# A change to a kernel

A Trainium2 kernel in Tile for eight cores. Each change is traced through the code before it is run; then its result is given, and at the end why.

## The inputs

From the reference program:

~~~python
kernel_name = 'mk_seq_postln_d1_jaxref_r8_65a276'
~~~

The reference program's inputs, by name, type and shape, before any split over the cores:

~~~text
L0_attn_hidden: bfloat16 [8, 256, 128]
L0_attn_W_in: bfloat16 [128, 1028]
L0_attn_dt_bias: bfloat16 [4]
L0_attn_A_log: bfloat16 [4]
L0_attn_norm_weight: bfloat16 [256]
L0_attn_W_out: bfloat16 [256, 128]
L0_ffn_shared_w1: bfloat16 [128, 512]
L0_ffn_shared_b1: bfloat16 [512]
L0_ffn_shared_w2: bfloat16 [512, 128]
L0_ffn_shared_b2: bfloat16 [128]
L0_ffn_router_w: bfloat16 [128, 8]
L0_ffn_router_b: bfloat16 [8]
L0_ffn_exp_w1: bfloat16 [8, 128, 512]
L0_ffn_exp_b1: bfloat16 [8, 512]
L0_ffn_exp_w2: bfloat16 [8, 512, 128]
L0_ffn_exp_b2: bfloat16 [8, 128]
~~~

## The kernel

This version passes the check below.

~~~python
import ml_dtypes
import numpy as np
from concourse import mybir
BF = mybir.dt.bfloat16
F32 = mybir.dt.float32
I32 = mybir.dt.int32
ACT = mybir.ActivationFunctionType
ALU = mybir.AluOpType
ENG = mybir.EngineType
PI = float(np.pi)
def input_shard_spec():
    return {"L0_attn_hidden": (("core_a", "core_b", "hbm"), None, None)}
def kernel(tc, ins, outs):
    nc = tc.nc
    out = outs[0]
    g = lambda n: ins[n]
    hid, W_in = g("L0_attn_hidden"), g("L0_attn_W_in")
    PE, ACTE, DVE, POOL, SP = nc.tensor, nc.scalar, nc.vector, nc.gpsimd, nc.sync
    u = np.arange(128)
    tri_np = (u[:, None] <= u[None, :]).astype(np.float32)
    mask_np = np.where(u[None, :] < u[:, None], -1e30, 0.0)
    hsel_np = (u[:, None] // 32 == np.arange(4)[None, :]).astype(np.float32)
    cb_np = np.concatenate([tri_np, np.ones((128, 128)), mask_np, hsel_np], axis=1)
    invf = (1.0 / 10000.0 ** (np.arange(32, dtype=np.float32) / 32)) / (2 * np.pi)
    cf_np = np.tile(invf, 4)[:, None].astype(np.float32).view(ml_dtypes.bfloat16)
    cb_d = nc.inline_tensor(np.concatenate([cb_np.astype(ml_dtypes.bfloat16), cf_np], axis=1), name="cb_const")
    with (
        tc.sbuf_pool(name="w", bufs=1) as wp,
        tc.sbuf_pool(name="a", bufs=1) as ap,
        tc.sbuf_pool(name="hs", bufs=4) as hsp,
        tc.psum_pool(name="ps", bufs=1) as ps,
        tc.manual_schedule(engines={ENG.Activation, ENG.DVE, ENG.PE, ENG.Pool, ENG.SP}),
    ):
        TT, TS, STT = DVE.tensor_tensor, DVE.tensor_scalar, DVE.scalar_tensor_tensor
        act, mm = ACTE.activation, PE.matmul
        def T(shape, dt, name):
            return ap.tile(shape, dt, name=name)
        def W(shape, name):
            return wp.tile(shape, BF, name=name)
        def P(shape, dt, name, tag):
            return ps.tile(shape, dt, name=name, tag=tag)
        x = W([128, 2, 128], "x")
        SP.dma_start(out=x[:], in_=hid[0].rearrange("(c p) d -> p c d", p=128))
        cb = W([128, 390], "cb")
        win = W([128, 516], "win")
        win2 = W([128, 512], "win2")
        ACTE.dma_start(out=win[:], in_=W_in[:, 512:1028])
        SP.dma_start(out=win2[:], in_=W_in[:, 0:512])
        SP.dma_start(out=cb[:], in_=cb_d[:, :])
        ACTE.preload_act_table_set("natural_log_exp_and_others")
        identb = W([128, 128], "identb")
        POOL.memset(identb[:], 1.0)
        POOL.affine_select(out=identb[:], in_=identb[:], pattern=[[-1, 128]], compare_op=ALU.is_equal, fill=0.0, base=0, channel_multiplier=1)
        dtb = W([1, 4], "dtb")
        POOL.dma_start(out=dtb[:], in_=g("L0_attn_dt_bias")[None, :])
        alog = W([128, 4], "alog")
        POOL.dma_start(out=alog[:], in_=g("L0_attn_A_log")[None, :].to_broadcast([128, 4]))
        consts = {}
        for nm, v in (("mhalf", -0.5), ("halfpi", PI / 2), ("eps6", 1e-6), ("eps5", 1e-5)):
            t = wp.tile([128, 1], F32, name=nm)
            POOL.memset(t[:], v)
            consts[nm] = t
        mhalf, halfpi, eps6, eps5 = (consts[k] for k in ("mhalf", "halfpi", "eps6", "eps5"))
        w1t = [W([128, 1, 512], "w1s"), W([128, 4, 512], "w1a"), W([128, 4, 512], "w1b")]
        wr = [W([128, 1, 512], "wrs"), W([128, 4, 512], "wra"), W([128, 4, 512], "wrb")]
        srcs = [g("L0_ffn_shared_w1")[None, :, :], g("L0_ffn_exp_w1")[0:4], g("L0_ffn_exp_w1")[4:8]]
        bsrc = [g("L0_ffn_shared_b1")[None, :], g("L0_ffn_exp_b1")[0:4], g("L0_ffn_exp_b1")[4:8]]
        w2t = [W([128, 1, 4, 128], "w2s"), W([128, 4, 4, 128], "w2a"), W([128, 4, 4, 128], "w2b")]
        w2src = [g("L0_ffn_shared_w2")[None, :, :], g("L0_ffn_exp_w2")[0:4], g("L0_ffn_exp_w2")[4:8]]
        wout = W([128, 2, 128], "wout")
        nw = W([128, 2], "nw")
        rwp = W([128, 8], "rwp")
        rwr = W([128, 8], "rwr")
        b2 = W([9, 128], "b2")
        def load_w1(k):
            n = srcs[k].shape[0]
            SP.dma_start(out=w1t[k][0:127], in_=srcs[k][:, 0:127, :].rearrange("e d f -> d e f"))
            SP.dma_start(out=wr[k][:], in_=srcs[k][:, 127, :][None, :, :].to_broadcast([128, n, 512]))
            SP.dma_start(out=w1t[k][127:128], in_=bsrc[k][None, :, :])
        load_w1(0)
        load_w1(1)
        SP.dma_start(out=wout[:], in_=g("L0_attn_W_out").rearrange("(c p) d -> p c d", p=128))
        SP.dma_start(out=nw[:], in_=g("L0_attn_norm_weight").rearrange("(c p) -> p c", p=128))
        SP.dma_start(out=rwp[0:127, :], in_=g("L0_ffn_router_w")[0:127, :])
        SP.dma_start(out=rwr[:], in_=g("L0_ffn_router_w")[127:128, :].to_broadcast([128, 8]))
        SP.dma_start(out=rwp[127:128, :], in_=g("L0_ffn_router_b")[None, :])
        SP.dma_start(out=w2t[0][:], in_=w2src[0].rearrange("e (p j) d -> p e j d", j=4))
        load_w1(2)
        for k in (1, 2):
            SP.dma_start(out=w2t[k][:], in_=w2src[k].rearrange("e (p j) d -> p e j d", j=4))
        SP.dma_start(out=b2[0:8, :], in_=g("L0_ffn_exp_b2")[:, :])
        SP.dma_start(out=b2[8:9, :], in_=g("L0_ffn_shared_b2")[None, :])
        def w1v(e):
            return w1t[0][:, 0, :] if e == 0 else w1t[1 + (e - 1) // 4][:, (e - 1) % 4, :]
        def w2v(e):
            return w2t[0][:, 0] if e == 0 else w2t[1 + (e - 1) // 4][:, (e - 1) % 4]
        def fold(e):
            k, i = (0, 0) if e == 0 else (1 + (e - 1) // 4, (e - 1) % 4)
            eng = DVE if e == 8 else POOL
            eng.tensor_tensor(out=w1t[k][0:127, i, :], in0=w1t[k][0:127, i, :], in1=wr[k][0:127, i, :], op=ALU.subtract)
        tri256, trib = cb[:, 0:256], cb[:, 0:128]
        onesb, maskb, hsel = cb[:, 128:256], cb[:, 256:384], cb[:, 384:388]
        cf = cb[:, 388:390].bitcast(F32)
        ones_row = W([1, 128], "ones_row")
        DVE.memset(ones_row[:], 1.0)
        xT = T([128, 258], BF, "xT")
        DVE.memset(xT[:, 256:258], 0.0)
        x1T = [T([128, 128], BF, f"x1T_{c}") for c in range(2)]
        for c in range(2):
            DVE.memset(x1T[c][96:128, :], 1.0)
        mvx, mx2 = [], []
        def xstats(c):
            st = T([128, 6], F32, f"stx{c}")
            DVE.bn_stats(out=st[:], in_=x[:, c, :])
            mv = T([128, 2], F32, f"mvx{c}")
            DVE.bn_aggr(out=mv[:], in_=st[:])
            m2 = T([128, 1], F32, f"mx2{c}")
            TS(out=m2[:], in0=mv[:, 0:1], scalar1=2.0, scalar2=None, op0=ALU.mult)
            mvx.append(mv)
            mx2.append(m2)
        xt_ps = P([128, 256], BF, "xt_ps", "b0")
        for c in range(2):
            PE.transpose(xt_ps[:, c * 128:(c + 1) * 128], x[:, c, :], identb[:])
        DVE.tensor_copy(out=xT[:, 0:256], in_=xt_ps[:])
        xstats(0)
        dt_ps = P([128, 2, 2, 4], F32, "dt_ps", "b1")
        for sh in range(2):
            for c in range(2):
                mm(dt_ps[:, sh, c, :], lhsT=xT[:, sh + c * 128: sh + c * 128 + 128], rhs=win[:, 512:516],
                   start=(sh == 0 and c == 0), stop=False, skip_group_check=True)
        mm(dt_ps[:], lhsT=ones_row[:], rhs=dtb[0:1, None, None, :].to_broadcast([1, 2, 2, 4]), start=False, stop=True, skip_group_check=True)
        pb = P([128, 2, 256], F32, "pb", "b3")
        pc = P([128, 2, 256], F32, "pc", "b4")
        px = P([128, 2, 256], F32, "px", "b5")
        pz = P([128, 2, 256], F32, "pz", "b6")
        for eo in range(2):
            mm(pb[:, eo, :], lhsT=win[:, eo:256:2], rhs=xT[:, 0:256], start=True, stop=True)
        for eo in range(2):
            mm(pc[:, eo, :], lhsT=win[:, 256 + eo:512:2], rhs=xT[:, 0:256], start=True, stop=True)
        for c in range(2):
            mm(pz[:, c, :], lhsT=win2[:, c * 128:(c + 1) * 128], rhs=xT[:, 0:256], start=True, stop=True)
        vm = T([128, 2, 2, 4], F32, "vm")
        TS(out=vm[:], in0=dt_ps[:], scalar1=40.0, scalar2=None, op0=ALU.min)
        ee = T([128, 2, 2, 4], F32, "ee")
        act(ee[:], vm[:], ACT.Exp)
        ll = T([128, 2, 2, 4], F32, "ll")
        act(ll[:], ee[:], ACT.Ln, bias=1.0)
        eA = T([128, 4], F32, "eA")
        act(eA[:], alog[:], ACT.Exp)
        ACTE.preload_act_table_set("silu_and_others")
        dth = T([128, 2, 4], BF, "dth")
        TT(out=dth[:], in0=dt_ps[:, 0], in1=ll[:, 0], op=ALU.max)
        dt = T([128, 2, 2, 4], F32, "dt")
        TT(out=dt[:], in0=dt_ps[:], in1=ll[:], op=ALU.max)
        dtl = T([128, 2, 4], BF, "dtl")
        TT(out=dtl[:], in0=dt[:, 0], in1=dth[:], op=ALU.subtract)
        eAb = eA[:, None, :].to_broadcast([128, 2, 4])
        dta = T([128, 2, 4], BF, "dta")
        STT(out=dta[:], in0=dt[:, 0], scalar=-1.0, in1=eAb, op0=ALU.mult, op1=ALU.mult)
        ndta = T([128, 2, 4], BF, "ndta")
        TT(out=ndta[:], in0=dt[:, 0], in1=eAb, op=ALU.mult)
        cum = [P([128, 128], F32, f"cum{c}", ["b2", "b0"][c]) for c in range(2)]
        for c in range(2):
            steps = [(t, b) for t in (dth, dtl) for b in range(c + 1)]
            for n, (t, b) in enumerate(steps):
                for h in range(4):
                    mm(cum[c][32 * h:32 * h + 32, :], lhsT=t[:, b, h:h + 1].to_broadcast([128, 32]), rhs=(trib if b == c else onesb),
                       start=(n == 0), stop=(n == len(steps) - 1), skip_group_check=True, tile_position=(0, 32 * h))
        bc = T([128, 2, 4, 128], BF, "bc")
        DVE.tensor_copy(out=bc[:, :, 0:2, :].rearrange("p c e t -> p e c t"), in_=pb[:].rearrange("p e (c t) -> p e c t", c=2))
        act(bc[:, :, 2:4, :].rearrange("p c e t -> p e c t"), pc[:].rearrange("p e (c t) -> p e c t", c=2), ACT.Copy)
        sz = T([128, 2, 256], BF, "sz")
        act(sz[:], pz[:], ACT.Silu)
        sn = [T([128, 128], BF, f"sn{c}") for c in range(2)]
        cs = [T([128, 128], BF, f"cs{c}") for c in range(2)]
        S2PI = 2 * PI * (1 - 2.0 ** -22)
        ki = [T([128, 128], I32, f"ki{c}") for c in range(2)]
        fr = [T([128, 128], F32, f"fr{c}") for c in range(2)]
        fa = [T([128, 128], F32, f"fa{c}") for c in range(2)]
        for c in range(2):
            TS(out=ki[c][:], in0=cum[c][:], scalar1=cf, scalar2=None, op0=ALU.mult)
        for c in range(2):
            STT(out=fr[c][:], in0=cum[c][:], scalar=cf, in1=ki[c][:], op0=ALU.mult, op1=ALU.subtract)
            act(sn[c][:], fr[c][:], ACT.Sin, scale=S2PI)
            STT(out=fa[c][:], in0=fr[c][:], scalar=-1.0, in1=fr[c][:], op0=ALU.mult, op1=ALU.max)
            act(cs[c][:], fa[c][:], ACT.Sin, scale=-S2PI, bias=halfpi[:, 0:1])
        ACTE.preload_act_table_set("natural_log_exp_and_others")
        for c in range(2):
            mm(px[:, c, :], lhsT=xT[:, c * 128:(c + 1) * 128], rhs=win2[:, 256:512], start=True, stop=True)
        D = T([128, 3, 4, 128], BF, "D")
        q_ps = P([128, 2, 4], F32, "q_ps", "b2")
        prod = T([128, 2, 2, 128], BF, "prod")
        def decay(k, tag):
            sb, tb = ((0, 0), (0, 1), (1, 1))[k]
            da = P([128, 4, 128], F32, f"da{k}", tag)
            steps = [(trib, ndta[:, sb, :, None].to_broadcast([128, 4, 128]))]
            if sb == tb:
                steps.append((identb[:], maskb[:, None, :].to_broadcast([128, 4, 128])))
            else:
                steps.append((onesb, dta[:, sb, :, None].to_broadcast([128, 4, 128])))
            for n, (l, r) in enumerate(steps):
                mm(da[:], lhsT=l, rhs=r, start=(n == 0), stop=False, skip_group_check=True)
            for h in range(4):
                mm(da[:, h, :], lhsT=dta[:, tb, h:h + 1].to_broadcast([128, 128]), rhs=trib, start=False, stop=(h == 3), skip_group_check=True)
            return da
        def rope_products(c):
            p1 = T([128, 4, 128], BF, f"p1_{c}")
            p2 = T([128, 4, 128], BF, f"p2_{c}")
            TT(out=p2[:], in0=bc[:, c], in1=sn[c][:, None, :].to_broadcast([128, 4, 128]), op=ALU.mult)
            TT(out=p1[:], in0=bc[:, c], in1=cs[c][:, None, :].to_broadcast([128, 4, 128]), op=ALU.mult)
            return p1, p2
        er = T([128, 2, 2, 128], BF, "er")
        orr = T([128, 2, 2, 128], BF, "orr")
        def rope_sums(c, p1, p2):
            TT(out=er[:, c], in0=p1[:, 0::2, :], in1=p2[:, 1::2, :], op=ALU.subtract)
            TT(out=orr[:, c], in0=p2[:, 0::2, :], in1=p1[:, 1::2, :], op=ALU.add)
        def qprod():
            for c in range(2):
                POOL.tensor_tensor(out=prod[:, c], in0=bc[:, c, 0:2, :], in1=bc[:, c, 2:4, :], op=ALU.mult)
            for c in range(2):
                for eo in range(2):
                    mm(q_ps[:, c, :], lhsT=prod[:, c, eo, :], rhs=hsel, start=(c == 0 and eo == 0), stop=(eo == 1), skip_group_check=True)
        whh = T([128, 2, 4], F32, "whh")
        gq = T([128, 2, 4], F32, "gq")
        xw = T([128, 2, 4, 64], BF, "xw")
        xg = T([128, 2, 4, 64], BF, "xg")
        def weigh(c, dst, wt):
            TT(out=dst[:, c], in0=px[:, c, :].rearrange("p (h q) -> p h q", h=4), in1=wt[:, c, :, None].to_broadcast([128, 4, 64]), op=ALU.mult)
        da0 = decay(0, "b7")
        fold(0)
        qprod()
        da1 = decay(1, "b0")
        POOL.tensor_tensor(out=whh[:], in0=dt[:, 0], in1=dt[:, 1], op=ALU.add)
        POOL.tensor_scalar(out=whh[:], in0=whh[:], scalar1=0.5, scalar2=None, op0=ALU.mult)
        pA = rope_products(0)
        rope_sums(0, *pA)
        STT(out=gq[:], in0=q_ps[:], scalar=-0.5, in1=dt[:, 1], op0=ALU.mult, op1=ALU.mult)
        pB = rope_products(1)
        M = T([128, 3, 4, 128], BF, "M")
        s = [P([128, 3, 128], F32, f"s{h}", ["b3", "b4", "b6", "b1"][h]) for h in range(4)]
        def scores(sb, t0, t1, col):
            for k, t in enumerate((er, orr)):
                for h in range(4):
                    rs = slice(32 * h, 32 * h + 32)
                    mm(s[h][:, col:col + t1 - t0, :], lhsT=t[rs, sb, 0, :], rhs=t[rs, t0:t1, 1, :], start=(k == 0), stop=(k == 1), skip_group_check=True, tile_position=(32 * h, 0))
        fold(1)
        scores(0, 0, 1, 0)
        weigh(0, xw, whh)
        weigh(0, xg, gq)
        act(D[:, 0], da0[:], ACT.Exp)
        act(D[:, 1], da1[:], ACT.Exp)
        yT = [P([128, 2, 128], F32, f"yT{c}", ["b7", "b5"][c]) for c in range(2)]
        def y_first(c):
            for pr in range(2):
                mm(yT[c][:, pr, :], lhsT=xg[:, c, 2 * pr:2 * pr + 2, :], rhs=identb[:], start=(pr == 0), stop=False, skip_group_check=True)
        def y_add(c, blk, sb, h, stop):
            po = slice(64 * (h % 2), 64 * (h % 2) + 64)
            mm(yT[c][po, h // 2, :], lhsT=xw[:, sb, h, :], rhs=M[:, blk, h, :], start=False, stop=stop, skip_group_check=True)
        da2 = decay(2, "b2")
        act(D[:, 2], da2[:], ACT.Exp)
        y_first(0)
        for h in range(4):
            TT(out=M[:, 0, h, :], in0=s[h][:, 0, :], in1=D[:, 0, h, :], op=ALU.mult)
        for h in range(4):
            y_add(0, 0, 0, h, True)
        nwf = wp.tile([128, 2], F32, name="nwf")
        POOL.tensor_copy(out=nwf[:], in_=nw[:])
        wo = W([128, 2, 128], "wo")
        for k in range(2):
            act(wo[:, k, :], wout[:, k, :], ACT.Copy, scale=nwf[:, k:k + 1])
        fold(2)
        MB = lambda h: TT(out=M[:, 1:3, h, :], in0=s[h][:, 1:3, :], in1=D[:, 1:3, h, :], op=ALU.mult)
        yg = [T([128, 2, 128], BF, f"yg{c}") for c in range(2)]
        sq = [T([128, 2, 128], BF, f"sq{c}") for c in range(2)]
        o_ps = [P([128, 128], F32, f"o{c}", ["b0", "b5"][c]) for c in range(2)]
        ss_ps = [P([128, 1], F32, f"ss{c}", ["b2", "b1"][c]) for c in range(2)]
        small = lambda nm: T([128, 1], F32, nm)
        r1 = [T([128, 128], F32, f"r1{c}") for c in range(2)]
        x1b = [T([128, 128], BF, f"x1b{c}") for c in range(2)]
        def gate(c):
            TT(out=yg[c][:], in0=yT[c][:], in1=sz[:, :, c * 128:(c + 1) * 128], op=ALU.mult)
        def oproj(c):
            for k in range(2):
                mm(o_ps[c][:], lhsT=yg[c][:, k, :], rhs=wo[:, k, :], start=(k == 0), stop=(k == 1))
        def sumsq(c):
            for k in range(2):
                mm(ss_ps[c][:], lhsT=sq[c][:, k, :], rhs=onesb[:, 0:1], start=(k == 0), stop=(k == 1))
        def rsqrt_act(src, scale, eps, nm):
            l, r = small("l" + nm), small("r" + nm)
            act(l[:], src, ACT.Ln, scale=scale, bias=eps[:, 0:1])
            act(r[:], l[:], ACT.Exp, scale=-0.5)
            return r
        def rsqrt_pool(src, scale, eps, nm):
            l, r = small("l" + nm), small("r" + nm)
            TS(out=l[:], in0=src, scalar1=scale, scalar2=eps, op0=ALU.mult, op1=ALU.add)
            POOL.tensor_tensor(out=r[:], in0=l[:], in1=mhalf[:], op=ALU.pow)
            return r
        def stats(src, nm):
            st, mv = T([128, 6], F32, f"st{nm}"), T([128, 2], F32, f"mv{nm}")
            DVE.bn_stats(out=st[:], in_=src)
            DVE.bn_aggr(out=mv[:], in_=st[:])
            return mv
        def norm(out_, src, mv, r):
            TS(out=out_, in0=src, scalar1=mv[:, 0:1], scalar2=r[:, 0:1], op0=ALU.subtract, op1=ALU.mult)
        def ostats(c):
            mvo = stats(o_ps[c][:], f"o{c}")
            junk = T([128, 128], BF, f"junk{c}")
            sxo = small(f"sxo{c}")
            STT(out=junk[:], in0=o_ps[c][:], scalar=2.0 / 128, in1=x[:, c, :], op0=ALU.mult, op1=ALU.mult, accum_out=sxo[:])
            nc2 = small(f"nc2{c}")
            STT(out=nc2[:], in0=mvo[:, 0:1], scalar=mx2[c][:, 0:1], in1=sxo[:], op0=ALU.mult, op1=ALU.subtract)
            return mvo, nc2
        def varsum(c, r, mvo, nc2):
            t1, var = small(f"t1{c}"), small(f"var{c}")
            STT(out=t1[:], in0=mvo[:, 1:2], scalar=r[:, 0:1], in1=nc2[:], op0=ALU.mult, op1=ALU.subtract)
            STT(out=var[:], in0=t1[:], scalar=r[:, 0:1], in1=mvx[c][:, 1:2], op0=ALU.mult, op1=ALU.add)
            return var
        def resid(c, r, mvo):
            STT(out=r1[c][:], in0=o_ps[c][:], scalar=r[:, 0:1], in1=x[:, c], op0=ALU.mult, op1=ALU.add)
            m = small(f"m1{c}")
            STT(out=m[:], in0=mvo[:, 0:1], scalar=r[:, 0:1], in1=mvx[c][:, 0:1], op0=ALU.mult, op1=ALU.add)
            return m
        fill_n = [0]
        def fill(n, tag):
            f = P([128, 512], F32, f"fill{fill_n[0]}", tag)
            fill_n[0] += 1
            for _ in range(n):
                mm(f[:], lhsT=identb[:], rhs=win2[:], start=True, stop=True)
        def tr(c, tag):
            xp = P([128, 128], BF, f"x1t{c}", tag)
            PE.transpose(xp[:], x1b[c][:], identb[:])
            DVE.tensor_copy(out=x1T[c][0:127, :], in_=xp[0:127, :])
        fill(2, "b2")
        TT(out=er[:, 1], in0=pB[0][:, 0::2, :], in1=pB[1][:, 1::2, :], op=ALU.subtract)
        gate(0)
        act(sq[0][:], yg[0][:], ACT.Square)
        TT(out=orr[:, 1], in0=pB[1][:, 0::2, :], in1=pB[0][:, 1::2, :], op=ALU.add)
        oproj(0)
        scores(0, 1, 2, 1)
        sumsq(0)
        scores(1, 1, 2, 2)
        rr = rsqrt_act(ss_ps[0][:], 1.0 / 256, eps6, "ra")
        mvo = ostats(0)
        weigh(1, xw, whh)
        var = varsum(0, rr, *mvo)
        m1 = resid(0, rr, mvo[0])
        rr = rsqrt_act(var[:], 1.0, eps5, "la")
        ACTE.preload_act_table_set("gelu_and_others")
        fill(6, "b2")
        MB(0)
        TS(out=x1b[0][:], in0=r1[0][:], scalar1=m1[:, 0:1], scalar2=rr[:, 0:1], op0=ALU.subtract, op1=ALU.mult)
        MB(1)
        tr(0, "b2")
        weigh(1, xg, gq)
        MB(2)
        MB(3)
        fold(3)
        fold(4)
        POOL.tensor_tensor(out=rwp[0:127, :], in0=rwp[0:127, :], in1=rwr[0:127, :], op=ALU.subtract)
        for e in (5, 6, 7):
            fold(e)
        acc = [T([128, 128], F32, f"acc{c}") for c in range(2)]
        every = [wp.tile([64, 8, 256], BF, name=f"every{c}") for c in range(2)]
        items = [(c, e) for c in range(2) for e in range(9)]
        hts = {}
        cbn, cbb = {}, {}
        ybank = {}
        def ffn1(i):
            c, e = items[i]
            hp = P([128, 4, 128], F32, f"h_{c}_{e}", ["b3", "b4", "b6"][i % 3])
            for j in range(4):
                mm(hp[:, j, :], lhsT=w1v(e)[:, j::4], rhs=x1T[c][:], start=True, stop=True)
            ht = hsp.tile([128, 4, 128], BF, name=f"ht_{c}_{e}", tag="ht")
            act(ht[:], hp[:], ACT.Gelu)
            hts[i] = ht
        def ffn2(i):
            c, e = items[i]
            if i == 17:
                ybank[0] = P([128, 2, 128], F32, f"y_{i}", "b5")
            elif i % 2 == 0:
                ybank[0] = P([128, 2, 128], F32, f"y_{i}", ["b7", "b2", "b1"][(i // 2) % 3])
            yp = ybank[0][:, i % 2, :]
            ht = hts.pop(i)
            for j in range(4):
                mm(yp, lhsT=ht[:, j, :], rhs=w2v(e)[:, j, :], start=(j == 0), stop=(j == 3))
            def add():
                if e == 0:
                    TT(out=acc[c][:], in0=yp, in1=x1b[c][:], op=ALU.add)
                else:
                    STT(out=acc[c][:], in0=yp, scalar=cbn[c][:, e - 1:e], in1=acc[c][:], op0=ALU.mult, op1=ALU.add)
            return add
        def router1(c):
            lg = P([128, 8], F32, f"lg{c}", "b0")
            mm(lg[:], lhsT=x1T[c][:], rhs=rwp[:], start=True, stop=True)
            mx = T([128, 8], F32, f"mx{c}")
            DVE.max(out=mx[:], in_=lg[:])
            df = T([128, 8], F32, f"df{c}")
            TS(out=df[:], in0=lg[:], scalar1=mx[:, 0:1], scalar2=None, op0=ALU.subtract)
            th = T([128, 8], F32, f"th{c}")
            act(th[:], df[:], ACT.Tanh, scale=0.5)
            return lg, mx, th
        def router2(c, lg, mx, th):
            om = T([128, 8], F32, f"om{c}")
            zz, se, dn, rc = small(f"zz{c}"), small(f"se{c}"), small(f"dn{c}"), small(f"rc{c}")
            ex = T([128, 8], F32, f"ex{c}")
            em = T([128, 8], F32, f"em{c}")
            cn = T([128, 8], F32, f"cn{c}")
            cx = T([128, 9], BF, f"cx{c}")
            cbn[c], cbb[c] = cn, cx
            POOL.memset(cx[:, 8:9], 1.0)
            TS(out=om[:], in0=th[:], scalar1=-1.0, scalar2=1.0, op0=ALU.mult, op1=ALU.add)
            yield
            DVE.reciprocal(out=om[:], in_=om[:])
            yield
            STT(out=ex[:], in0=th[:], scalar=1.0, in1=om[:], op0=ALU.add, op1=ALU.mult, accum_out=zz[:])
            yield
            STT(out=em[:], in0=lg[:], scalar=mx[:, 1:2], in1=ex[:], op0=ALU.is_ge, op1=ALU.mult, accum_out=se[:])
            yield
            STT(out=dn[:], in0=zz[:], scalar=1e-9, in1=se[:], op0=ALU.mult, op1=ALU.add)
            yield
            DVE.reciprocal(out=rc[:], in_=dn[:])
            yield
            TS(out=cn[:], in0=em[:], scalar1=rc[:, 0:1], scalar2=None, op0=ALU.mult)
            TS(out=cx[:, 0:8], in0=em[:], scalar1=rc[:, 0:1], scalar2=None, op0=ALU.mult)
            yield
        ct = [T([9, 128], BF, f"ct{c}") for c in range(2)]
        def bias2a(c):
            ctp = P([9, 128], BF, f"ctp{c}", "b0")
            PE.transpose(ctp[:], cbb[c][:], identb[:])
            DVE.tensor_copy(out=ct[c][:], in_=ctp[:])
        def bias2b(c):
            by = P([128, 128], F32, f"by{c}", "b0")
            mm(by[:], lhsT=ct[c][:], rhs=b2[:], start=True, stop=True)
            TT(out=acc[c][:], in0=by[:], in1=acc[c][:], op=ALU.add)
        mine = [T([128, 128], BF, f"mine{c}") for c in range(2)]
        def send(c):
            with tc.collective(replica_groups=[list(range(8))], shared_outs=[every[c][:]], sems=1) as col:
                (recv,) = col.sems
                col.remote_dma_broadcast_einops(every[c][:], mine[c][:], remote_sem=recv, repeat="R (a b) f -> S a R (b f)", sizes={"b": 2})
                col.wait_inc(recv, 16, acquire=[every[c][:]])
            SP.dma_start(out=out[:, c * 128:(c + 1) * 128, :].rearrange("r (a b) d -> a r (b d)", b=2), in_=every[c][:])
        adds = {}
        st = {}
        def step(i):
            if i + 2 < len(items):
                ffn1(i + 2)
            adds[i] = ffn2(i)
        ffn1(0)
        ffn1(1)
        lmt = router1(0)
        r2 = router2(0, *lmt)
        y_first(1)
        for h in range(4):
            y_add(1, 1, 0, h, False)
            y_add(1, 2, 1, h, True)
        gate(1)
        TT(out=sq[1][:], in0=yg[1][:], in1=yg[1][:], op=ALU.mult)
        step(0)
        oproj(1)
        sumsq(1)
        xstats(1)
        next(r2)
        rr = rsqrt_pool(ss_ps[1][:], 1.0 / 256, 1e-6, "rb")
        next(r2)
        mvo = ostats(1)
        next(r2)
        step(1)
        next(r2)
        next(r2)
        next(r2)
        var = varsum(1, rr, *mvo)
        next(r2)
        rr2 = rsqrt_pool(var[:], 1.0, 1e-5, "lb")
        m1 = resid(1, rr, mvo[0])
        adds[0]()
        adds[1]()
        step(2)
        TS(out=x1b[1][:], in0=r1[1][:], scalar1=m1[:, 0:1], scalar2=rr2[:, 0:1], op0=ALU.subtract, op1=ALU.mult)
        step(3)
        step(4)
        tr(1, "b5")
        fold(8)
        adds[2]()
        adds[3]()
        step(5)
        lmt = router1(1)
        r2 = router2(1, *lmt)
        adds[4]()
        next(r2)
        step(6)
        next(r2)
        adds[5]()
        next(r2)
        next(r2)
        bias2a(0)
        step(7)
        bias2b(0)
        next(r2)
        adds[6]()
        next(r2)
        adds[7]()
        next(r2)
        step(8)
        step(9)
        adds[8]()
        mv = stats(acc[0][:], "fa")
        adds[9]()
        rr = rsqrt_pool(mv[:, 1:2], 1.0, 1e-5, "fa")
        step(10)
        bias2a(1)
        step(11)
        bias2b(1)
        adds[10]()
        norm(mine[0][:], acc[0][:], mv, rr)
        send(0)
        adds[11]()
        for i in (12, 14):
            step(i)
            step(i + 1)
            adds[i]()
            adds[i + 1]()
        ACTE.preload_act_table_set("natural_log_exp_and_others")
        step(16)
        step(17)
        adds[16]()
        adds[17]()
        mv = stats(acc[1][:], "fb")
        rr = rsqrt_act(mv[:, 1:2], 1.0, eps5, "fb")
        norm(mine[1][:], acc[1][:], mv, rr)
        send(1)
~~~

## The check

Each version is built for the chip and then run in the instruction-level simulator with its race detector on. The run must end, and the outputs must be finite and agree with the reference within bounds. A version can fail by a data race, a semaphore race, a deadlock, NaN or inf, wrong values, a read of memory that it has not written, or a refusal by the build. The simulator fills memory that was never written with NaN and refuses most reads of bytes that still belong to an earlier tile. Tile gives a tile its slot at its first write; tiles of one tag take their slots in the order in which the code first writes them, while other ready work may be reordered; a deadlock over slots is found when the kernel is built.

## Change 1, to the kernel above

~~~diff
--- before.py
+++ after.py
@@ -62,42 +62,33 @@
             consts[nm] = t
         mhalf, halfpi, eps6, eps5 = (consts[k] for k in ("mhalf", "halfpi", "eps6", "eps5"))
         w1t = [W([128, 1, 512], "w1s"), W([128, 4, 512], "w1a"), W([128, 4, 512], "w1b")]
-        wr = [W([128, 1, 512], "wrs"), W([128, 4, 512], "wra"), W([128, 4, 512], "wrb")]
-        srcs = [g("L0_ffn_shared_w1")[None, :, :], g("L0_ffn_exp_w1")[0:4], g("L0_ffn_exp_w1")[4:8]]
-        bsrc = [g("L0_ffn_shared_b1")[None, :], g("L0_ffn_exp_b1")[0:4], g("L0_ffn_exp_b1")[4:8]]
         w2t = [W([128, 1, 4, 128], "w2s"), W([128, 4, 4, 128], "w2a"), W([128, 4, 4, 128], "w2b")]
+        w1src = [g("L0_ffn_shared_w1")[None, :, :], g("L0_ffn_exp_w1")[0:4], g("L0_ffn_exp_w1")[4:8]]
         w2src = [g("L0_ffn_shared_w2")[None, :, :], g("L0_ffn_exp_w2")[0:4], g("L0_ffn_exp_w2")[4:8]]
         wout = W([128, 2, 128], "wout")
         nw = W([128, 2], "nw")
-        rwp = W([128, 8], "rwp")
-        rwr = W([128, 8], "rwr")
+        rw = W([128, 8], "rw")
+        rb = W([1, 8], "rb")
         b2 = W([9, 128], "b2")
-        def load_w1(k):
-            n = srcs[k].shape[0]
-            SP.dma_start(out=w1t[k][0:127], in_=srcs[k][:, 0:127, :].rearrange("e d f -> d e f"))
-            SP.dma_start(out=wr[k][:], in_=srcs[k][:, 127, :][None, :, :].to_broadcast([128, n, 512]))
-            SP.dma_start(out=w1t[k][127:128], in_=bsrc[k][None, :, :])
-        load_w1(0)
-        load_w1(1)
+        b1 = W([128, 9, 128], "b1")
         SP.dma_start(out=wout[:], in_=g("L0_attn_W_out").rearrange("(c p) d -> p c d", p=128))
         SP.dma_start(out=nw[:], in_=g("L0_attn_norm_weight").rearrange("(c p) -> p c", p=128))
-        SP.dma_start(out=rwp[0:127, :], in_=g("L0_ffn_router_w")[0:127, :])
-        SP.dma_start(out=rwr[:], in_=g("L0_ffn_router_w")[127:128, :].to_broadcast([128, 8]))
-        SP.dma_start(out=rwp[127:128, :], in_=g("L0_ffn_router_b")[None, :])
-        SP.dma_start(out=w2t[0][:], in_=w2src[0].rearrange("e (p j) d -> p e j d", j=4))
-        load_w1(2)
-        for k in (1, 2):
-            SP.dma_start(out=w2t[k][:], in_=w2src[k].rearrange("e (p j) d -> p e j d", j=4))
+        SP.dma_start(out=w1t[1][:], in_=w1src[1].rearrange("e d f -> d e f"))
+        SP.dma_start(out=b1[0:128:32, 1:9, :], in_=g("L0_ffn_exp_b1").rearrange("e (j p) -> j e p", j=4))
+        SP.dma_start(out=b1[0:128:32, 0, :], in_=g("L0_ffn_shared_b1").rearrange("(j p) -> j p", j=4))
+        SP.dma_start(out=rw[:], in_=g("L0_ffn_router_w")[:, :])
+        SP.dma_start(out=rb[:], in_=g("L0_ffn_router_b")[None, :])
+        SP.dma_start(out=w2t[1][:], in_=w2src[1].rearrange("e (j p) d -> p e j d", j=4))
+        SP.dma_start(out=w1t[2][:], in_=w1src[2].rearrange("e d f -> d e f"))
+        SP.dma_start(out=w2t[2][:], in_=w2src[2].rearrange("e (j p) d -> p e j d", j=4))
+        SP.dma_start(out=w1t[0][:], in_=w1src[0].rearrange("e d f -> d e f"))
+        SP.dma_start(out=w2t[0][:], in_=w2src[0].rearrange("e (j p) d -> p e j d", j=4))
         SP.dma_start(out=b2[0:8, :], in_=g("L0_ffn_exp_b2")[:, :])
         SP.dma_start(out=b2[8:9, :], in_=g("L0_ffn_shared_b2")[None, :])
         def w1v(e):
             return w1t[0][:, 0, :] if e == 0 else w1t[1 + (e - 1) // 4][:, (e - 1) % 4, :]
         def w2v(e):
             return w2t[0][:, 0] if e == 0 else w2t[1 + (e - 1) // 4][:, (e - 1) % 4]
-        def fold(e):
-            k, i = (0, 0) if e == 0 else (1 + (e - 1) // 4, (e - 1) % 4)
-            eng = DVE if e == 8 else POOL
-            eng.tensor_tensor(out=w1t[k][0:127, i, :], in0=w1t[k][0:127, i, :], in1=wr[k][0:127, i, :], op=ALU.subtract)
         tri256, trib = cb[:, 0:256], cb[:, 0:128]
         onesb, maskb, hsel = cb[:, 128:256], cb[:, 256:384], cb[:, 384:388]
         cf = cb[:, 388:390].bitcast(F32)
@@ -106,8 +97,6 @@
         xT = T([128, 258], BF, "xT")
         DVE.memset(xT[:, 256:258], 0.0)
         x1T = [T([128, 128], BF, f"x1T_{c}") for c in range(2)]
-        for c in range(2):
-            DVE.memset(x1T[c][96:128, :], 1.0)
         mvx, mx2 = [], []
         def xstats(c):
             st = T([128, 6], F32, f"stx{c}")
@@ -123,6 +112,7 @@
             PE.transpose(xt_ps[:, c * 128:(c + 1) * 128], x[:, c, :], identb[:])
         DVE.tensor_copy(out=xT[:, 0:256], in_=xt_ps[:])
         xstats(0)
+        xstats(1)
         dt_ps = P([128, 2, 2, 4], F32, "dt_ps", "b1")
         for sh in range(2):
             for c in range(2):
@@ -203,17 +193,15 @@
             for h in range(4):
                 mm(da[:, h, :], lhsT=dta[:, tb, h:h + 1].to_broadcast([128, 128]), rhs=trib, start=False, stop=(h == 3), skip_group_check=True)
             return da
-        def rope_products(c):
-            p1 = T([128, 4, 128], BF, f"p1_{c}")
-            p2 = T([128, 4, 128], BF, f"p2_{c}")
-            TT(out=p2[:], in0=bc[:, c], in1=sn[c][:, None, :].to_broadcast([128, 4, 128]), op=ALU.mult)
-            TT(out=p1[:], in0=bc[:, c], in1=cs[c][:, None, :].to_broadcast([128, 4, 128]), op=ALU.mult)
-            return p1, p2
+        p1 = [T([128, 4, 128], BF, f"p1_{c}") for c in range(2)]
+        p2 = [T([128, 4, 128], BF, f"p2_{c}") for c in range(2)]
+        def rope_product(eng, c, dst, w):
+            eng.tensor_tensor(out=dst[c][:], in0=bc[:, c], in1=w[c][:, None, :].to_broadcast([128, 4, 128]), op=ALU.mult)
         er = T([128, 2, 2, 128], BF, "er")
         orr = T([128, 2, 2, 128], BF, "orr")
-        def rope_sums(c, p1, p2):
-            TT(out=er[:, c], in0=p1[:, 0::2, :], in1=p2[:, 1::2, :], op=ALU.subtract)
-            TT(out=orr[:, c], in0=p2[:, 0::2, :], in1=p1[:, 1::2, :], op=ALU.add)
+        def rope_sums(eng, c):
+            eng.tensor_tensor(out=er[:, c], in0=p1[c][:, 0::2, :], in1=p2[c][:, 1::2, :], op=ALU.subtract)
+            eng.tensor_tensor(out=orr[:, c], in0=p2[c][:, 0::2, :], in1=p1[c][:, 1::2, :], op=ALU.add)
         def qprod():
             for c in range(2):
                 POOL.tensor_tensor(out=prod[:, c], in0=bc[:, c, 0:2, :], in1=bc[:, c, 2:4, :], op=ALU.mult)
@@ -227,15 +215,19 @@
         def weigh(c, dst, wt):
             TT(out=dst[:, c], in0=px[:, c, :].rearrange("p (h q) -> p h q", h=4), in1=wt[:, c, :, None].to_broadcast([128, 4, 64]), op=ALU.mult)
         da0 = decay(0, "b7")
-        fold(0)
+        wo = W([128, 2, 128], "wo")
+        POOL.tensor_tensor(out=wo[:], in0=wout[:], in1=nw[:, :, None].to_broadcast([128, 2, 128]), op=ALU.mult)
         qprod()
         da1 = decay(1, "b0")
         POOL.tensor_tensor(out=whh[:], in0=dt[:, 0], in1=dt[:, 1], op=ALU.add)
         POOL.tensor_scalar(out=whh[:], in0=whh[:], scalar1=0.5, scalar2=None, op0=ALU.mult)
-        pA = rope_products(0)
-        rope_sums(0, *pA)
+        rope_product(DVE, 0, p2, sn)
+        rope_product(DVE, 0, p1, cs)
+        rope_product(POOL, 1, p1, cs)
+        rope_sums(DVE, 0)
         STT(out=gq[:], in0=q_ps[:], scalar=-0.5, in1=dt[:, 1], op0=ALU.mult, op1=ALU.mult)
-        pB = rope_products(1)
+        rope_product(DVE, 1, p2, sn)
+        rope_sums(POOL, 1)
         M = T([128, 3, 4, 128], BF, "M")
         s = [P([128, 3, 128], F32, f"s{h}", ["b3", "b4", "b6", "b1"][h]) for h in range(4)]
         def scores(sb, t0, t1, col):
@@ -243,7 +235,6 @@
                 for h in range(4):
                     rs = slice(32 * h, 32 * h + 32)
                     mm(s[h][:, col:col + t1 - t0, :], lhsT=t[rs, sb, 0, :], rhs=t[rs, t0:t1, 1, :], start=(k == 0), stop=(k == 1), skip_group_check=True, tile_position=(32 * h, 0))
-        fold(1)
         scores(0, 0, 1, 0)
         weigh(0, xw, whh)
         weigh(0, xg, gq)
@@ -263,12 +254,6 @@
             TT(out=M[:, 0, h, :], in0=s[h][:, 0, :], in1=D[:, 0, h, :], op=ALU.mult)
         for h in range(4):
             y_add(0, 0, 0, h, True)
-        nwf = wp.tile([128, 2], F32, name="nwf")
-        POOL.tensor_copy(out=nwf[:], in_=nw[:])
-        wo = W([128, 2, 128], "wo")
-        for k in range(2):
-            act(wo[:, k, :], wout[:, k, :], ACT.Copy, scale=nwf[:, k:k + 1])
-        fold(2)
         MB = lambda h: TT(out=M[:, 1:3, h, :], in0=s[h][:, 1:3, :], in1=D[:, 1:3, h, :], op=ALU.mult)
         yg = [T([128, 2, 128], BF, f"yg{c}") for c in range(2)]
         sq = [T([128, 2, 128], BF, f"sq{c}") for c in range(2)]
@@ -329,39 +314,37 @@
         def tr(c, tag):
             xp = P([128, 128], BF, f"x1t{c}", tag)
             PE.transpose(xp[:], x1b[c][:], identb[:])
-            DVE.tensor_copy(out=x1T[c][0:127, :], in_=xp[0:127, :])
+            DVE.tensor_copy(out=x1T[c][:], in_=xp[:])
         fill(2, "b2")
-        TT(out=er[:, 1], in0=pB[0][:, 0::2, :], in1=pB[1][:, 1::2, :], op=ALU.subtract)
+        for h in range(4):
+            act(xw[:, 1, h, :], px[:, 1, 64 * h:64 * h + 64], ACT.Copy, scale=whh[:, 1, h:h + 1])
+        scores(0, 1, 2, 1)
+        scores(1, 1, 2, 2)
         gate(0)
         act(sq[0][:], yg[0][:], ACT.Square)
-        TT(out=orr[:, 1], in0=pB[1][:, 0::2, :], in1=pB[0][:, 1::2, :], op=ALU.add)
         oproj(0)
-        scores(0, 1, 2, 1)
         sumsq(0)
-        scores(1, 1, 2, 2)
+        MB(0)
         rr = rsqrt_act(ss_ps[0][:], 1.0 / 256, eps6, "ra")
         mvo = ostats(0)
-        weigh(1, xw, whh)
         var = varsum(0, rr, *mvo)
         m1 = resid(0, rr, mvo[0])
         rr = rsqrt_act(var[:], 1.0, eps5, "la")
         ACTE.preload_act_table_set("gelu_and_others")
         fill(6, "b2")
-        MB(0)
+        MB(1)
+        MB(2)
         TS(out=x1b[0][:], in0=r1[0][:], scalar1=m1[:, 0:1], scalar2=rr[:, 0:1], op0=ALU.subtract, op1=ALU.mult)
-        MB(1)
+        weigh(1, xg, gq)
         tr(0, "b2")
-        weigh(1, xg, gq)
-        MB(2)
         MB(3)
-        fold(3)
-        fold(4)
-        POOL.tensor_tensor(out=rwp[0:127, :], in0=rwp[0:127, :], in1=rwr[0:127, :], op=ALU.subtract)
-        for e in (5, 6, 7):
-            fold(e)
+        y_first(1)
+        for h in range(4):
+            y_add(1, 1, 0, h, False)
+            y_add(1, 2, 1, h, True)
         acc = [T([128, 128], F32, f"acc{c}") for c in range(2)]
         every = [wp.tile([64, 8, 256], BF, name=f"every{c}") for c in range(2)]
-        items = [(c, e) for c in range(2) for e in range(9)]
+        items = [(c, e) for c in range(2) for e in (1, 2, 3, 4, 5, 6, 7, 8, 0)]
         hts = {}
         cbn, cbb = {}, {}
         ybank = {}
@@ -369,7 +352,9 @@
             c, e = items[i]
             hp = P([128, 4, 128], F32, f"h_{c}_{e}", ["b3", "b4", "b6"][i % 3])
             for j in range(4):
-                mm(hp[:, j, :], lhsT=w1v(e)[:, j::4], rhs=x1T[c][:], start=True, stop=True)
+                mm(hp[:, j, :], lhsT=b1[32 * j:32 * j + 1, e, :], rhs=onesb[32 * j:32 * j + 1, :], start=(j == 0), stop=False, skip_group_check=True, tile_position=(32 * j, 0))
+            for j in range(4):
+                mm(hp[:, j, :], lhsT=w1v(e)[:, j * 128:(j + 1) * 128], rhs=x1T[c][:], start=False, stop=True, skip_group_check=True)
             ht = hsp.tile([128, 4, 128], BF, name=f"ht_{c}_{e}", tag="ht")
             act(ht[:], hp[:], ACT.Gelu)
             hts[i] = ht
@@ -381,17 +366,23 @@
                 ybank[0] = P([128, 2, 128], F32, f"y_{i}", ["b7", "b2", "b1"][(i // 2) % 3])
             yp = ybank[0][:, i % 2, :]
             ht = hts.pop(i)
+            if e == 0:
+                mm(yp, lhsT=ct[c][:], rhs=b2[:], start=True, stop=False, skip_group_check=True)
+                mm(yp, lhsT=identb[:], rhs=x1b[c][:], start=False, stop=False, skip_group_check=True)
             for j in range(4):
-                mm(yp, lhsT=ht[:, j, :], rhs=w2v(e)[:, j, :], start=(j == 0), stop=(j == 3))
+                mm(yp, lhsT=ht[:, j, :], rhs=w2v(e)[:, j, :], start=(j == 0 and e > 0), stop=(j == 3), skip_group_check=True)
             def add():
                 if e == 0:
-                    TT(out=acc[c][:], in0=yp, in1=x1b[c][:], op=ALU.add)
+                    TT(out=acc[c][:], in0=yp, in1=acc[c][:], op=ALU.add)
+                elif e == 1:
+                    TS(out=acc[c][:], in0=yp, scalar1=cbn[c][:, 0:1], scalar2=None, op0=ALU.mult)
                 else:
                     STT(out=acc[c][:], in0=yp, scalar=cbn[c][:, e - 1:e], in1=acc[c][:], op0=ALU.mult, op1=ALU.add)
             return add
         def router1(c):
             lg = P([128, 8], F32, f"lg{c}", "b0")
-            mm(lg[:], lhsT=x1T[c][:], rhs=rwp[:], start=True, stop=True)
+            mm(lg[:], lhsT=ones_row[:], rhs=rb[:], start=True, stop=False)
+            mm(lg[:], lhsT=x1T[c][:], rhs=rw[:], start=False, stop=True)
             mx = T([128, 8], F32, f"mx{c}")
             DVE.max(out=mx[:], in_=lg[:])
             df = T([128, 8], F32, f"df{c}")
@@ -428,10 +419,6 @@
             ctp = P([9, 128], BF, f"ctp{c}", "b0")
             PE.transpose(ctp[:], cbb[c][:], identb[:])
             DVE.tensor_copy(out=ct[c][:], in_=ctp[:])
-        def bias2b(c):
-            by = P([128, 128], F32, f"by{c}", "b0")
-            mm(by[:], lhsT=ct[c][:], rhs=b2[:], start=True, stop=True)
-            TT(out=acc[c][:], in0=by[:], in1=acc[c][:], op=ALU.add)
         mine = [T([128, 128], BF, f"mine{c}") for c in range(2)]
         def send(c):
             with tc.collective(replica_groups=[list(range(8))], shared_outs=[every[c][:]], sems=1) as col:
@@ -449,37 +436,31 @@
         ffn1(1)
         lmt = router1(0)
         r2 = router2(0, *lmt)
-        y_first(1)
-        for h in range(4):
-            y_add(1, 1, 0, h, False)
-            y_add(1, 2, 1, h, True)
         gate(1)
         TT(out=sq[1][:], in0=yg[1][:], in1=yg[1][:], op=ALU.mult)
+        oproj(1)
         step(0)
-        oproj(1)
         sumsq(1)
-        xstats(1)
-        next(r2)
         rr = rsqrt_pool(ss_ps[1][:], 1.0 / 256, 1e-6, "rb")
         next(r2)
         mvo = ostats(1)
         next(r2)
         step(1)
-        next(r2)
-        next(r2)
         next(r2)
         var = varsum(1, rr, *mvo)
         next(r2)
         rr2 = rsqrt_pool(var[:], 1.0, 1e-5, "lb")
         m1 = resid(1, rr, mvo[0])
+        next(r2)
+        next(r2)
+        next(r2)
         adds[0]()
-        adds[1]()
         step(2)
         TS(out=x1b[1][:], in0=r1[1][:], scalar1=m1[:, 0:1], scalar2=rr2[:, 0:1], op0=ALU.subtract, op1=ALU.mult)
+        adds[1]()
         step(3)
         step(4)
         tr(1, "b5")
-        fold(8)
         adds[2]()
         adds[3]()
         step(5)
@@ -487,14 +468,13 @@
         r2 = router2(1, *lmt)
         adds[4]()
         next(r2)
+        adds[5]()
+        next(r2)
+        bias2a(0)
+        next(r2)
         step(6)
         next(r2)
-        adds[5]()
-        next(r2)
-        next(r2)
-        bias2a(0)
         step(7)
-        bias2b(0)
         next(r2)
         adds[6]()
         next(r2)
@@ -506,13 +486,12 @@
         mv = stats(acc[0][:], "fa")
         adds[9]()
         rr = rsqrt_pool(mv[:, 1:2], 1.0, 1e-5, "fa")
+        POOL.tensor_scalar(out=mine[0][:], in0=acc[0][:], scalar1=mv[:, 0:1], scalar2=rr[:, 0:1], op0=ALU.subtract, op1=ALU.mult)
+        send(0)
         step(10)
+        step(11)
         bias2a(1)
-        step(11)
-        bias2b(1)
         adds[10]()
-        norm(mine[0][:], acc[0][:], mv, rr)
-        send(0)
         adds[11]()
         for i in (12, 14):
             step(i)
~~~

### Trace

1. Hunks in order.
 - Loads: `wr`, `srcs`, `bsrc`, `rwp`, `rwr`, `load_w1`, `fold` go. `rw`, `rb`, `b1` [128,9,128] (rows 0, 32, 64, 96) come, and `w2t` is read as `(j p)`.
 - `x1T` loses its ones row. `xstats(1)` moves early.
 - Rope: `p1`/`p2` become lists, and part of the c=1 work moves to POOL. `wo` is now made on POOL before `qprod`.
 - Middle: the ACT `wo` goes. `tr` copies 128 rows, `xw[:,1]` is made by four ACT copies, and scores, MB and `y_first(1)` are reordered.
 - FFN: `items` puts e=0 last in each half. `ffn1` adds four K=1 bias matmuls per `hp` bank. `ffn2` adds `ct`/`b2` and identity matmuls for e=0. `router1` adds a bias matmul, and `bias2b` goes.
 - Tail: the `next(r2)`, `bias2a`, `adds` and `step` calls are reordered, and `mine[0]` moves to POOL.

2. Do w1 and w2 still agree? Block j of hidden units is `w1v(e)[:, j * 128:(j + 1) * 128]`. Its w2 rows come from `(j p)`, so row j*128+p sits at `[p, e, j]`. `b1` from `e (j p) -> j e p` puts row j on partition 32j. The three agree. `b1[0:128:32, ...]` steps partitions in dim 0 only, and only rows 32j are read by `b1[32 * j:32 * j + 1, e, :]`, so nothing unwritten is touched.

3. Accumulate bits in `hp`: the j=0 bias has `start=True` and clears the bank's bits. The biases for j=1, 2, 3 find them clear and overwrite their own columns, and the four K=128 matmuls then add. The sums come out right in issue order.

4. Can those bias matmuls meet in one bank? They use `tile_position=(32 * j, 0)` for j=0..3, all writing one `hp` tile in one bank over all four quadrants. The Trainium skill's PSUM page states that different row tiles may not access the same bank at the same time, with software left to order them. `scores` gives each row tile its own `s[h]`, in b3, b4, b6 and b1. Here the four are adjacent on PE with nothing between them but queue order. This is a real hazard at 128 columns per write; whether the run reports it is not shown.

5. Rope: `rope_product(POOL, 1, p1, cs)` and `rope_product(DVE, 1, p2, sn)` both precede `rope_sums(POOL, 1)`, so `er[:, 1]` and `orr[:, 1]` are written before `scores(0, 1, 2, 1)`. POOL reads only SBUF operands here: `bc`, `cs`, `p1`, `p2`, `wout`, `nw`, `acc`, `mv`, `rr`.

6. Slots in the middle part. `yT1` takes b5 from `px`, whose last reader, `weigh(1, xg, gq)`, precedes `y_first(1)`. The new ACT reads of `px` come earlier still. `s0`, `s1` and `s2` end at `MB(3)`, before `ffn1(0)` takes b3. `o1` takes b5 after `gate(1)` has read `yT1`. `lg0` takes b0 after `resid(0)` has read `o0`. These close.

7. First router: `router2` has seven yields, and `cn` and `cx` are written in the seventh segment. The new calls are one after `rsqrt_pool`, one after `ostats(1)`, one after `step(1)`, one after `varsum`, and three after `resid`. That makes seven before `adds[0]()`, which reads `cbn[0][:, 0:1]`. `lg0`'s last read is in segment 4. No b0 tile is written in between.

8. Second router: `router1(1)` writes `lg1` into b0. Its `df` reads `lg1`, and the later reader is segment 4, `STT(out=em[:], in0=lg[:], ...)`. The new calls run: `adds[4]`, next (segment 1, `om`), `adds[5]`, next (segment 2, reciprocal), `bias2a(0)`, next (segment 3, `ex`), `step(6)`, next (segment 4, `em`). So `bias2a(0)` stands two segments before the last reader of `lg1`. In the earlier order four `next(r2)` calls stood ahead of it.

9. What does `bias2a(0)` need? `P([9, 128], BF, f"ctp{c}", "b0")` is in the same tag with `bufs=1`. The PE transpose is its first write and needs `lg1` released, which needs `em` on DVE. Next on DVE in the code is `DVE.tensor_copy(out=ct[c][:], in_=ctp[:])`, which waits for that transpose. `em` is behind that copy on DVE.

10. Is there a way out? `tc.manual_schedule(engines={... ENG.DVE, ENG.PE ...})` names DVE and PE, so the written order is taken as the order on each queue. The Trainium skill's tensor page describes the Vector queue as strict FIFO, so the chip will not pass `em` around the copy. The cycle is: transpose waits for `em`, `em` waits behind the copy, copy waits for the transpose. There is only one b0 slot. Only a reordering of `em` and its forerunner `ex` ahead of the copy when the kernel is built would break it, and the scheduler's own lines are not printed.

11. The rest of the tail. Second-router calls total seven by `adds[7]()`, before `adds[9]` reads `cbn[1]`. `bias2a(1)` comes after `lg1` is finished, and `ct[1]` is written before `step(17)`. The `items` index 8 is (0,0), so `adds[8]` completes `acc[0]` before `stats`. `adds[0]` and `adds[9]` write `acc` first through `TS`, so no unwritten `acc` is read. In `ffn2` for e=0 the `ct` matmul starts the group, and the identity and four w2 matmuls add.

12. Weighing: two faults stand. The b0 cycle of steps 8 to 10 follows from the written order on DVE and would be met when the kernel is built. The row-tile bank sharing of step 4 could be met only in a run. The forecast is a deadlock over the b0 slot; the main doubt is whether the builder may move `em` ahead of the `ct` copy.

Verdict before the run: it deadlocks (chance of passing: 17 in 100).

### Result

The version deadlocked.

~~~text
concourse.bass_interp.DeadlockException: Deadlock detected!
Tile ctp0_655 (needed by I-656, InstMatmult from kernel.py::420) is waiting for a slot of tag 'b0' of pool 'ps' (bufs=1); all of that tag's slots are held by lg1_632.
If the tiles on a line above must be live at the same time, raise bufs= for their tag or give some of them another tag.
Core 0, ins I-657, InstTensorCopy from kernel.py::421 deadlocked waiting for instruction I-656, InstMatmult from kernel.py::420 to complete in instruction I-657
Core 0, ins I-658, InstTensorScalarPtr from kernel.py::406 deadlocked waiting for instruction I-657, InstTensorCopy from kernel.py::421 to start in instruction I-658
Core 0, ins I-660, InstMatmult from kernel.py::355 deadlocked waiting for instruction I-656, InstMatmult from kernel.py::420 to start in instruction I-660
Core 0, ins I-661, InstMatmult from kernel.py::355 deadlocked waiting for instruction I-660, InstMatmult from kernel.py::355 to start in instruction I-661
Core 0, ins I-662, InstMatmult from kernel.py::355 deadlocked waiting for instruction I-661, InstMatmult from kernel.py::355 to start in instruction I-662
Core 0, ins I-664, InstMatmult from kernel.py::357 deadlocked waiting for instruction I-661, InstMatmult from concourse/k
~~~

## Trying a fix

Steps 8 to 10 found this fault. `ctp0_655` needs the b0 slot held by `lg1_632`; I-656 is the transpose and I-657 its copy. I-658 is segment 3, likely `ex`, queued behind that copy; `em` follows. The message is cut at line 357.

~~~diff
--- before.py
+++ after.py
@@ -471,8 +471,8 @@
         adds[5]()
         next(r2)
+        next(r2)
+        step(6)
+        next(r2)
         bias2a(0)
-        next(r2)
-        step(6)
-        next(r2)
         step(7)
         next(r2)
~~~

Segment 4 now reads `lg1` before `ctp0` asks for b0, and nothing ahead of `em` waits for the `ct` copy. `ct[0]` is still written before `step(8)`, and the second router keeps seven calls. `bias2a(1)` already follows the last reader. The main risk is the hidden hazard of step 4: four row tiles write one `hp` bank with only queue order between them, which the run may report. Wrong values are a smaller doubt. Chance of passing: 72 in 100.

The patched version failed with a data race.

~~~text
concourse.bass_interp.WorkerRaceCondition: Worker process crashed during simulation: 1 (exit code 1), 2 (exit code 1), 3 (exit code 1), 4 (exit code 1), 5 (exit code 1), 6 (exit code 1), 7 (exit code 1), 8 (exit code 1)
Worker 1 raised bass_rust.PsumBankConflict: PSUM bank conflict (core 0): PE WRITE(h_0_1_452) and the earlier PE WRITE(h_0_1_452) both use PSUM bank 2, partitions 0-31, and nothing orders them: the earlier instruction is PE instruction #230 and engine PE is only synchronized with PE instructions through #208. PSUM collision: two Tensor Engine matmuls from different row tiles (stationary operands at SBUF partitions 0 and 32, tiling mode 32x128) write the same PSUM bank quadrant (partitions 0-127 and 0-127) without ordering. The PE array runs different row tiles of one tiling mode concurrently; o [cut]
[cut]
~~~

### A second try, on top of the first

The run gets past the b0 deadlock, and the hazard it hid now shows, the one step 4 found. In `ffn1`, the bias matmuls for j=0 and j=1 take their stationary operands from partitions 0 and 32 through `b1[32 * j:32 * j + 1, e, :]`, and both write `h_0_1_452`, bank 2. The message names tiling mode 32x128 and PE instruction #230, with PE synchronized only through #208. j=2 and j=3 add two more row tiles. Worker and message are cut. A repair has to keep all four biases in one row tile: `b1` becomes one row on partition 0 with 512 columns per expert, in the same j-block order. A bank for each j would cost tags that are all in use. `scores` already has a bank per row tile.

~~~diff
--- before.py
+++ after.py
@@ -71,10 +71,10 @@
         rb = W([1, 8], "rb")
         b2 = W([9, 128], "b2")
-        b1 = W([128, 9, 128], "b1")
+        b1 = W([1, 9, 512], "b1")
         SP.dma_start(out=wout[:], in_=g("L0_attn_W_out").rearrange("(c p) d -> p c d", p=128))
         SP.dma_start(out=nw[:], in_=g("L0_attn_norm_weight").rearrange("(c p) -> p c", p=128))
         SP.dma_start(out=w1t[1][:], in_=w1src[1].rearrange("e d f -> d e f"))
-        SP.dma_start(out=b1[0:128:32, 1:9, :], in_=g("L0_ffn_exp_b1").rearrange("e (j p) -> j e p", j=4))
-        SP.dma_start(out=b1[0:128:32, 0, :], in_=g("L0_ffn_shared_b1").rearrange("(j p) -> j p", j=4))
+        SP.dma_start(out=b1[0:1, 1:9, :], in_=g("L0_ffn_exp_b1")[None, :, :])
+        SP.dma_start(out=b1[0:1, 0, :], in_=g("L0_ffn_shared_b1")[None, :])
         SP.dma_start(out=rw[:], in_=g("L0_ffn_router_w")[:, :])
         SP.dma_start(out=rb[:], in_=g("L0_ffn_router_b")[None, :])
@@ -353,5 +353,5 @@
             hp = P([128, 4, 128], F32, f"h_{c}_{e}", ["b3", "b4", "b6"][i % 3])
             for j in range(4):
-                mm(hp[:, j, :], lhsT=b1[32 * j:32 * j + 1, e, :], rhs=onesb[32 * j:32 * j + 1, :], start=(j == 0), stop=False, skip_group_check=True, tile_position=(32 * j, 0))
+                mm(hp[:, j, :], lhsT=b1[0:1, e, j * 128:(j + 1) * 128], rhs=ones_row[:], start=(j == 0), stop=False, skip_group_check=True)
             for j in range(4):
                 mm(hp[:, j, :], lhsT=w1v(e)[:, j * 128:(j + 1) * 128], rhs=x1T[c][:], start=False, stop=True, skip_group_check=True)
~~~

All four bias matmuls now start at partition 0, so no two row tiles meet in `hp`. The K=1 form followed by K=128 matches `router1`, and `dt_ps` mixes both sizes in a version that passes. `b1` grows from 2304 to 9216 bytes per partition, the total of the removed `wr` tiles, so space should hold. A fault further on, hidden until now, or wrong values remain possible. Chance of passing: 80 in 100.

The patched version passed the check.

The run confirms both patches together; neither was passed alone, and the patched version was not run on a chip. The b0 cycle is gone, and the four biases share one row tile, so both faults are cured. Given up are the early place of `bias2a(0)`, two segments sooner, and the spread of `b1` over four partitions. The second try says that a repair "has to" keep the biases in one row tile, which is too strict: an ordering between the row tiles, or a bank for each, would also meet the rule. No other place to mend shows in the printed code.

## Why change 1 failed

Two rules decide the case. The first is in the message and the code: where `tc.manual_schedule` fixes an engine's order, as here for DVE, the last reader of a tile in a one-slot tag must stand, on its own engine, ahead of any work that waits for the next tile. Before the change, four `next(r2)` calls ahead of `bias2a(0)` kept that order.

The second is on the Trainium skill's PSUM page: matmuls from different row tiles may not write one bank and quadrant at the same time, and software has to order them. Tile adds nothing to queue order between two TensorE accesses to one bank of one tile when nothing stands between them, as with these bias matmuls. Before the change `ffn1` had no bias matmuls: the bias was row 127 of the w1 tiles, met by the ones row of `x1T`. Matmuls of one row tile need nothing more than queue order here.

On a chip. The build stops while the instructions are being ordered, so no program exists and nothing reaches a chip.

The trace in hindsight. The forecast was right. Steps 8 to 10 decided it, and the result settles step 10's doubt: `em` was not moved ahead of the copy.

Step 4 was right as well. The first try removed the deadlock, and its run then reported the row tiles, which answers what step 4 left open. The patched version has one row tile there and passes.

Step 6 is false in "`s0`, `s1` and `s2` end at `MB(3)`": they end at `MB(0)`, `MB(1)` and `MB(2)`; `MB(3)` reads `s3`. Step 11 is false in "total seven by `adds[7]()`": six stand before it and the seventh follows it, still ahead of `adds[9]`.

To carry over. When a call that takes a one-slot PSUM tag is moved among generator steps, list the steps that still read the tag's present tile. Check that none is written after an instruction on the same engine that waits for the new tile. When small matmuls are added to one bank, check that those which write the same quadrant take their stationary operands from one row tile, or that something more than queue order keeps them apart.
